# A change to a kernel

A Trainium2 kernel in Tile for eight cores. Each change is traced through the code before it is run; then its result is given, and at the end why.

## The reference

~~~python
import numpy as np
import jax
import jax.numpy as jnp
def _softmax(x, axis=-1):
    return jax.nn.softmax(x, axis=axis)
def _gelu(x):
    return jax.nn.gelu(x, approximate=True)
def _silu(x):
    return jax.nn.silu(x)
def _sigmoid(x):
    return jax.nn.sigmoid(x)
def _layernorm(x, axis=-1, eps=1e-05):
    m = jnp.mean(x, axis=axis, keepdims=True)
    v = jnp.var(x, axis=axis, keepdims=True)
    return (x - m) / jnp.sqrt(v + eps)
def _scatter_add(tgt, idx, src, axis=0):
    return tgt.at[idx].add(src)
def _segment_sum(src, seg, n):
    return jax.ops.segment_sum(src, seg, n)
kernel_name = 'mk_macaron_d1_jaxref_r8_cf4d0b'
def setup_float32(seed: int=0):
    np.random.seed(seed)
    _w = jnp.asarray
    def _L0_attn_setup():
        import jax, jax.numpy as jnp
        import numpy as np
        B, L, D_MODEL = (2, 256, 128)
        NH, FD = (16, 16)
        HD = D_MODEL // NH
        EPS = 1e-12
        def taylor_exp(x):
            d = x.shape[-1]
            rd = np.sqrt(float(d))
            rrd = np.sqrt(rd)
            r2 = np.sqrt(2.0)
            x2 = (x[..., :, None] * x[..., None, :]).reshape(x.shape[:-1] + (d * d,)) / (rd * r2)
            ones = jnp.ones(x.shape[:-1] + (1,), dtype=x.dtype)
            return jnp.concatenate([ones, x / rrd, x2], axis=-1)
        key = jax.random.key(0)
        ks = jax.random.split(key, 5)
        x = jax.random.normal(ks[0], (B, L, D_MODEL), dtype=jnp.float32)
        s = 0.02
        Wq = jax.random.normal(ks[1], (D_MODEL, NH * FD), dtype=jnp.float32) * s
        Wk = jax.random.normal(ks[2], (D_MODEL, NH * FD), dtype=jnp.float32) * s
        Wv = jax.random.normal(ks[3], (D_MODEL, NH * HD), dtype=jnp.float32) * s
        Wo = jax.random.normal(ks[4], (NH * HD, D_MODEL), dtype=jnp.float32) * s
        return {'x': x, 'Wq': Wq, 'Wk': Wk, 'Wv': Wv, 'Wo': Wo}
    _L0_attn_in = _L0_attn_setup()
    def _L0_ffn_setup():
        import jax, jax.numpy as jnp
        import numpy as np
        B, S, D, H = (8, 128, 128, 512)
        E, R = (3, 8)
        SCALING = 1.0 / R
        def _mole(x, W, b, A, Bm, Rw):
            gates = jax.nn.softmax(jnp.einsum('bsd,de->bse', x, Rw), axis=-1)
            base = jnp.einsum('bsd,dh->bsh', x, W) + b
            z = jnp.einsum('bsd,edr->ebsr', x, A)
            zg = z * jnp.transpose(gates, (2, 0, 1))[..., None]
            lora = jnp.einsum('ebsr,erh->bsh', zg, Bm)
            return base + SCALING * lora
        key = jax.random.key(0)
        ks = jax.random.split(key, 12)
        s = lambda k, shape, scale: jax.random.normal(k, shape, dtype=jnp.float32) * scale
        return {'x': s(ks[0], (B, S, D), 1.0), 'W1': s(ks[1], (D, H), D ** (-0.5)), 'b1': jnp.zeros((H,), jnp.float32), 'A1': s(ks[2], (E, D, R), D ** (-0.5)), 'B1': s(ks[3], (E, R, H), 0.0) + s(ks[4], (E, R, H), R ** (-0.5)), 'R1': s(ks[5], (D, E), D ** (-0.5)), 'W2': s(ks[6], (H, D), H ** (-0.5)), 'b2': jnp.zeros((D,), jnp.float32), 'A2': s(ks[7], (E, H, R), H ** (-0.5)), 'B2': s(ks[8], (E, R, D), R ** (-0.5)), 'R2': s(ks[9], (H, E), H ** (-0.5))}
    _L0_ffn_in = _L0_ffn_setup()
    _d = {'L0_attn_x': _L0_attn_in['x'], 'L0_attn_Wq': _L0_attn_in['Wq'], 'L0_attn_Wk': _L0_attn_in['Wk'], 'L0_attn_Wv': _L0_attn_in['Wv'], 'L0_attn_Wo': _L0_attn_in['Wo'], 'L0_ffn_W1': _L0_ffn_in['W1'], 'L0_ffn_b1': _L0_ffn_in['b1'], 'L0_ffn_A1': _L0_ffn_in['A1'], 'L0_ffn_B1': _L0_ffn_in['B1'], 'L0_ffn_R1': _L0_ffn_in['R1'], 'L0_ffn_W2': _L0_ffn_in['W2'], 'L0_ffn_b2': _L0_ffn_in['b2'], 'L0_ffn_A2': _L0_ffn_in['A2'], 'L0_ffn_B2': _L0_ffn_in['B2'], 'L0_ffn_R2': _L0_ffn_in['R2']}
    _x0 = _d['L0_attn_x']
    _d['L0_attn_x'] = jax.random.normal(jax.random.fold_in(jax.random.key(0), 1), (32, 256, 128), dtype=_x0.dtype)
    del _x0
    return _d
def reference_float32(L0_attn_x, L0_attn_Wq, L0_attn_Wk, L0_attn_Wv, L0_attn_Wo, L0_ffn_W1, L0_ffn_b1, L0_ffn_A1, L0_ffn_B1, L0_ffn_R1, L0_ffn_W2, L0_ffn_b2, L0_ffn_A2, L0_ffn_B2, L0_ffn_R2):
    def _L0_attn_ref(x, Wq, Wk, Wv, Wo):
        import jax, jax.numpy as jnp
        import numpy as np
        B, L, D_MODEL = (2, 256, 128)
        NH, FD = (16, 16)
        HD = D_MODEL // NH
        EPS = 1e-12
        def taylor_exp(x):
            d = x.shape[-1]
            rd = np.sqrt(float(d))
            rrd = np.sqrt(rd)
            r2 = np.sqrt(2.0)
            x2 = (x[..., :, None] * x[..., None, :]).reshape(x.shape[:-1] + (d * d,)) / (rd * r2)
            ones = jnp.ones(x.shape[:-1] + (1,), dtype=x.dtype)
            return jnp.concatenate([ones, x / rrd, x2], axis=-1)
        b, l, _ = x.shape
        q = (x @ Wq).reshape(b, l, NH, FD).transpose(0, 2, 1, 3)
        k = (x @ Wk).reshape(b, l, NH, FD).transpose(0, 2, 1, 3)
        v = (x @ Wv).reshape(b, l, NH, HD).transpose(0, 2, 1, 3)
        qf = taylor_exp(q)
        kf = taylor_exp(k)
        A = jnp.einsum('bhnd,bhmd->bhnm', qf, kf)
        A = jnp.tril(A)
        y = jnp.einsum('bhnm,bhme->bhne', A, v)
        z = 1.0 / (jnp.einsum('bhld,bhld->bhl', qf, jnp.cumsum(kf, axis=2)) + EPS)
        y = y * z[..., None]
        y = y.transpose(0, 2, 1, 3).reshape(b, l, NH * HD)
        return y @ Wo
    def _L0_ffn_ref(x, W1, b1, A1, B1, R1, W2, b2, A2, B2, R2):
        import jax, jax.numpy as jnp
        import numpy as np
        B, S, D, H = (8, 128, 128, 512)
        E, R = (3, 8)
        SCALING = 1.0 / R
        def _mole(x, W, b, A, Bm, Rw):
            gates = jax.nn.softmax(jnp.einsum('bsd,de->bse', x, Rw), axis=-1)
            base = jnp.einsum('bsd,dh->bsh', x, W) + b
            z = jnp.einsum('bsd,edr->ebsr', x, A)
            zg = z * jnp.transpose(gates, (2, 0, 1))[..., None]
            lora = jnp.einsum('ebsr,erh->bsh', zg, Bm)
            return base + SCALING * lora
        h = _mole(x, W1, b1, A1, B1, R1)
        h = jax.nn.relu(h)
        return _mole(h, W2, b2, A2, B2, R2)
    x = L0_attn_x
    x = x + 0.5 * _L0_ffn_ref(_layernorm(x, axis=-1), L0_ffn_W1, L0_ffn_b1, L0_ffn_A1, L0_ffn_B1, L0_ffn_R1, L0_ffn_W2, L0_ffn_b2, L0_ffn_A2, L0_ffn_B2, L0_ffn_R2)
    x = x + _L0_attn_ref(_layernorm(x, axis=-1), L0_attn_Wq, L0_attn_Wk, L0_attn_Wv, L0_attn_Wo)
    x = x + 0.5 * _L0_ffn_ref(_layernorm(x, axis=-1), L0_ffn_W1, L0_ffn_b1, L0_ffn_A1, L0_ffn_B1, L0_ffn_R1, L0_ffn_W2, L0_ffn_b2, L0_ffn_A2, L0_ffn_B2, L0_ffn_R2)
    return x
_drawn_inputs = setup_float32
def setup_float32(seed=0):
    import zlib
    import numpy as np
    out = dict(_drawn_inputs(seed))
    spreads = {'L0_ffn_b1': (0.0, 0.1), 'L0_ffn_b2': (0.0, 0.1)}
    factors = {'L0_attn_Wq': 8.0,
     'L0_attn_Wk': 8.0,
     'L0_attn_Wv': 4.787,
     'L0_attn_Wo': 5.316,
     'L0_ffn_R2': 3.334}
    for name, (base, spread) in spreads.items():
        noise = np.random.default_rng([zlib.crc32(name.encode()), seed]).standard_normal(out[name].shape)
        drawn = base * np.exp(spread * noise) if base else spread * noise
        out[name] = jnp.asarray(drawn.astype(out[name].dtype))
    for name, factor in factors.items():
        out[name] = (out[name] * factor).astype(out[name].dtype)
    return out
def setup_inputs():
    return {k: jnp.asarray(v).astype(jnp.bfloat16) for k, v in setup_float32(0).items()}
def reference(**inputs):
    out = reference_float32(**{k: v.astype(jnp.float32) for k, v in inputs.items()})
    return jax.tree.map(lambda v: v.astype(jnp.bfloat16), out)
~~~

## The kernel

This version passes the check below.

~~~python
from contextlib import ExitStack
import concourse.bass as bass
from concourse import mybir
from concourse.libnrt import (
    PhysicalAddress,
    get_dma_mask_from_physical,
    logical_to_physical_core_id,
)
ACT = mybir.ActivationFunctionType
ALU = mybir.AluOpType
AX = mybir.AxisListType
F32 = mybir.dt.float32
BF16 = mybir.dt.bfloat16
NB = 4
EPS_LN = 1e-5
EPS_Z = 1e-12
def input_shard_spec():
    return {"L0_attn_x": (("core_a", "core_b", "hbm"), None, None)}
ORDER = """
0G 2D w w w w w w w w w w w w w w w 33P3 27D 28D 5G 4D 29D 34D 30G w w w w w 9P4 1D 31G 10A 11D w w
w 35P3 36D w 191P4 37D 12P5 186D 38G 192A 185D 32G 8G 39A 187D w 193P4 13A 40D 348P6 41D 42D 23G
194D 188A 43D 195D 343D w w w 44P3 46P0 189A 342D 45A 49P5 196D 349D 197A 47P 344D 190A 198D 50P
199D 345A 200D 22G 48D 204P3 51A 350P1 207P6 201G 3G 351D 52P4 346A 202P2 26D 53P 347A 24G 352D
203A 54D 353D 25G 55D 205P 354A 56D 208P 355D 356D 57A 206A 64P2 58D 59D 65P 60D 357D 209A 61D 358G
500D w w 62P3 210P1 499D 505P5 63D 211P 359P4 501D 506A 66P 212D 20P3 502G 360A 213D 67D w 14P5 21A
214G 68D 7G 503G 361P3 215A 15A 69D 17A 362P 216D 19A 70D 222P2 218D 217D 507P0 71D 364P6 219G 508D
72A 18D 504G 509D 6G 220P1 16D 365P 73A 510D 221A 223P 75D 511A 74D 366A 224P 512D 513D 76P1 514D
518P5 225D 515G 77A 521P0 226D 363A 516P6 227D 78P1 517D 83P2 228D 79A 80D 81P4 84A 522P 229D 82D
367P3 230G 85P1 523A 519P 231G 368P 86D 87P44 520A 105P20 114P65 369D 370D 123P0 88A 115D 371G 233G
99P1c 120P57 102P0d 372A 106A 232G 96P4b 116N 374D 100A 373D 234P6 379P3 375D 103D 121A 376G 111P2f
93P1e 235A 122G 377P5 380P 97A 104N 378D 238P6 107D 89G 524P0 94A 381P 239D 236P4 101G 112A 525P
133P 98G 240P5 383D 129P 237A 135P 526D 113G 382D 128P 90P61 108P15 385D 117P26 241A 384D 95G 527D
132P 118A 130P 386D 127P 528G 109D 124P 387G 242P5 126P 529A 91A 119G 271P20 250P44 253P3f 243A
110N 531D 131P 388G 530D 272D 251A 134P 265P1d 256P67 262P09 254A 92G 274P58 277P42 389G 273N 532D
257A 390D 125P 533G 536P2 275A 258D 534P3 537P 263A 535D 391P6 266A 538P 392D 259P5b 268P33 136A
540D 278A 247P1c 542D 137A 539D 279G 393P4 248A 252D 541D 395P6 138D 255G 269A 397P2 260D 396A 270G
399P0 280P0 394A 249G 261N 276D 139P3 398A 267G 244P5e 410P61 404P15 407P46 140D 264D 400A 543D
291P 245A 405D 284P 544G 285P 287P 283P 545G 408A 292P 289P 282P 416P38 401P0f 411A 406N 246D
419P4a 546G 413P17 434P59 547G 417D 402A 428P63 420A 548P2 286P 290P 418N 412D 281P 549A 288P 421G
414D 141P3 435A 554P4 403G 429A 409G 552P2 415N 293D 142D 555A 550P0 430G 294D 553A 425P14 422P32
431P5d 295D 436G 551D 556P6 426A 437P0 557D 432A 296P4 427G 441P 143D 149P1 144D 423A 297D 570P0e
576P50 433G 145D 150A 424D 558P31 567P6b 561P4c 146G 571A 577D 147G 446P 151P2 568A 298P1 439P 444P
440P 562A 578N 152D 447P 299D 569G 445P 449P 443P 153D 559A 448P 148G 301D 442P 154G 438P 563D
564P49 585P14 591P5a 155A 582P05 450A 560G 157D 588P68 156D 579P37 300D 451A 573P22 572G 586A 452D
592D 589A 594P0 587G 306P1 580A 453P6 590G 601P 593N 307D 565A 599P 596P 302D 162P5 158D 581G 583D
454A 604P 566G 595P 303A 598P 574A 308P4 455P1 165P3 584N 159D 304A 309D 575G 160P0 310D 605P 456D
602P 311G 606P 161A 597P 600P 457D 312A 603P 305A 463P2 458D 163P 607A 313D 314D 459D 608A 315D
166P 464A 316G 609D 460A 465P2 164A 317P0 610P4 466D 319P1 467D 461A 611D 318A 322P5 468D 612P6
469A 320P 167A 470D 613D 168P4 323P 321A 471D 169P 472D 614D 620P2 473G 479P6 462A 170D 615D 324A
171D 474P0 621D 476P3 172G 475D 325P1 616D 326P 173A 622P0 477P 617A 327D 623D 480P 174D 175D 618A
624D 633P2 478A 176D 328D 625G 481D 180P5 329G 626A 177G 181P 330A 619A 627D 178P4 628D 482P6 629D
483P 331D 179A 636P3 630D 333D 484D 631P0 332D 182P 485D 337P4 334G 632D 183D 486G 634P 184D 487A
335P1 637P 635A 656G 336D 338P 489D 488D 339P 638A 490D 639P2 494P0 491G 340D 341D 640P 651P5 657G
641D 492P3 652P 642D 493A 495P 643D 644A 496P 645D 646D 647D 498D 648G 497D w w w w w w w w w w w
649P6 658G 650A 653P 654D 655D 659G
"""
class Slot:
    def __init__(self, tag):
        self.tag, self.idx = tag, 0
class Node:
    def __init__(self, num, cost, deps, emit, get, rel, tie, t0, need):
        self.num, self.cost, self.deps, self.emit = num, cost, deps, emit
        self.get, self.rel, self.tie, self.t0, self.need = get, rel, tie, t0, need
class Graph:
    def __init__(self):
        self.nodes = []
    def add(self, cost, deps, emit, get=(), rel=(), tie=None, t0=0.0, need=None):
        deps = [d if isinstance(d, tuple) else (d, 0.0) for d in deps if d is not None]
        node = Node(len(self.nodes), cost, deps, emit, get, rel, tie, t0, need)
        self.nodes.append(node)
        return node
    def issue(self, order, filler):
        names = {"P": "PE", "A": "ACT", "D": "DVE", "G": "POOL", "S": "SP", "N": "NONE"}
        for token in order.split():
            if token == "w":
                filler()
                continue
            cut = next(k for k, c in enumerate(token) if c in names)
            node = self.nodes[int(token[:cut])]
            for slot, c in zip(node.get, token[cut + 1 :]):
                slot.idx = int(c, 16)
            node.emit(names[token[cut]])
def kernel(tc, ins, outs):
    nc = tc.nc
    out = outs[0]
    x_in = ins["L0_attn_x"]
    with ExitStack() as st:
        st.enter_context(tc.manual_schedule())
        cst = st.enter_context(tc.tile_pool(name="cst", bufs=1))
        per = st.enter_context(tc.tile_pool(name="per", bufs=1))
        ps = st.enter_context(tc.tile_pool(name="ps", bufs=1, space=bass.MemoryType.PSUM))
        bank = [ps.tile([128, 512], F32, name=f"bank{k}") for k in range(7)]
        bankY = ps.tile([128, 512], F32, name="bankY")
        bufA = [cst.tile([128, 512], BF16, name=f"A{k}") for k in range(16)]
        def psum(slot, dt=F32):
            v = bank[slot.idx][:]
            return v if dt == F32 else v.bitcast(BF16)
        graph = Graph()
        add = graph.add
        xb = [cst.tile([128, 2, 128], BF16, name=f"xb{b}") for b in range(NB)]
        def load_x(b):
            nc.sync.dma_start(out=xb[b][:], in_=x_in[b].rearrange("(p j) d -> p j d", j=2))
        raw1 = cst.tile([128, 27], BF16, name="raw1")
        raww1 = cst.tile([128, 512], BF16, name="raww1")
        rawqk = cst.tile([128, 512], BF16, name="rawqk")
        rawv = cst.tile([128, 128], BF16, name="rawv")
        ra1 = cst.tile([128, 27], BF16, name="ra1")
        w1 = cst.tile([128, 512], BF16, name="w1")
        ra2 = cst.tile([128, 4, 27], BF16, name="ra2")
        w2 = cst.tile([128, 4, 128], BF16, name="w2")
        wq = cst.tile([128, 2, 2, 128], BF16, name="wq")
        wk = cst.tile([128, 2, 128], BF16, name="wk")
        wv = cst.tile([128, 128], BF16, name="wv")
        wo = cst.tile([128, 128], BF16, name="wo")
        b1z = cst.tile([128, 2, 512], BF16, name="b1z")
        b2z = cst.tile([128, 2, 128], BF16, name="b2z")
        load_x(0)
        nc.scalar.dma_start(out=raw1[:, 0:3], in_=ins["L0_ffn_R1"][:, :])
        nc.sync.dma_start(
            out=raw1[:, 3:27].rearrange("d (e r) -> d e r", e=3),
            in_=ins["L0_ffn_A1"][:, :, :].rearrange("e d r -> d e r"),
        )
        nc.scalar.dma_start(out=raww1[:], in_=ins["L0_ffn_W1"][:, :])
        nc.scalar.preload_act_table_set("natural_log_exp_and_others")
        load_x(1)
        still = cst.tile([128, 128], BF16, name="still")
        nc.vector.memset(still[:], 0.0)
        epsl = cst.tile([128, 1], F32, name="epsl")
        nc.vector.memset(epsl[:], EPS_LN)
        idn = cst.tile([128, 128], BF16, name="idn")
        nc.gpsimd.memset(idn[:], 1.0)
        nc.gpsimd.affine_select(idn[:], idn[:], pattern=[[1, 128]], compare_op=ALU.is_equal, fill=0.0, base=0, channel_multiplier=-1)
        nc.vector.memset(b1z[:], 0.0)
        nc.vector.memset(b2z[:], 0.0)
        nc.sync.dma_start(out=b1z[0:24, 0, :], in_=ins["L0_ffn_B1"][:, :, :].rearrange("e r h -> (e r) h"))
        nc.sync.dma_start(out=b1z[24:25, 0, :], in_=ins["L0_ffn_b1"][:].rearrange("(o h) -> o h", o=1))
        load_x(2)
        nc.sync.dma_start(out=ra2[:, :, 0:3], in_=ins["L0_ffn_R2"][:, :].rearrange("(c p) e -> p c e", p=128))
        for e in range(3):
            nc.sync.dma_start(
                out=ra2[:, :, 3 + 8 * e : 11 + 8 * e],
                in_=ins["L0_ffn_A2"][e].rearrange("(c p) r -> p c r", p=128),
            )
        nc.sync.dma_start(out=w2[:], in_=ins["L0_ffn_W2"][:, :].rearrange("(c p) d -> p c d", p=128))
        nc.sync.dma_start(out=b2z[0:24, 0, :], in_=ins["L0_ffn_B2"][:, :, :].rearrange("e r h -> (e r) h"))
        nc.sync.dma_start(out=b2z[24:25, 0, :], in_=ins["L0_ffn_b2"][:].rearrange("(o h) -> o h", o=1))
        nc.sync.dma_start(out=rawqk[:, 0:256], in_=ins["L0_attn_Wq"][:, :])
        nc.sync.dma_start(out=rawqk[:, 256:512], in_=ins["L0_attn_Wk"][:, :])
        nc.sync.dma_start(out=rawv[:], in_=ins["L0_attn_Wv"][:, :])
        load_x(3)
        nc.sync.dma_start(out=wo[:], in_=ins["L0_attn_Wo"][:, :])
        NZ = 2 * NB
        zgs = cst.tile([128, NZ, 128], BF16, name="zgs")
        nc.vector.memset(zgs[:, 0:2, :], 0.0)
        mhalf = cst.tile([128, 2], F32, name="mhalf")
        nc.vector.memset(mhalf[:], -0.5)
        eps2 = cst.tile([128, 1], F32, name="eps2")
        nc.vector.memset(eps2[:], 2.0 * EPS_Z)
        cmat = cst.tile([128, 128], BF16, name="cmat")
        nc.vector.tensor_scalar(cmat[:], idn[:], -1.0 / 128.0, None, ALU.add)
        tri = cst.tile([128, 256], BF16, name="tri")
        triq = cst.tile([128, 256], BF16, name="triq")
        vaug = [cst.tile([128, 2, 16, 9], BF16, name=f"vaug{k}") for k in range(NB)]
        def mm(o, lhsT, rhs, start, stop):
            nc.tensor.matmul(o, lhsT=lhsT, rhs=rhs, start=start, stop=stop, skip_group_check=True)
        def filler():
            mm(bankY[:, 384:512], still[:], still[:], True, True)
        def veng(e):
            return nc.vector if e == "DVE" else nc.gpsimd
        def set_const(t, v, n):
            return add({"DVE": 10 + 0.53 * n, "POOL": 20 + 0.86 * n}, [], lambda e: veng(e).memset(t, v))
        def make_tri(e):
            nc.gpsimd.memset(tri[:], 1.0)
            nc.gpsimd.affine_select(tri[:], tri[:], pattern=[[1, 256]], compare_op=ALU.is_ge, fill=0.0, base=0, channel_multiplier=-1)
        n_tri = add({"POOL": 585}, [], make_tri)
        n_triq = add(
            {"DVE": 140, "POOL": 380}, [n_tri], lambda e: veng(e).tensor_scalar(triq[:], tri[:], 0.25, None, ALU.mult)
        )
        n_zgs = [None, set_const(zgs[:, 2:4, :], 0.0, 256), set_const(zgs[:, 4:NZ, :], 0.0, 512)]
        n_va = [set_const(vaug[b][:, :, :, 8:9], 1.0, 32) for b in range(NB)]
        n_wq0 = set_const(wq[:], 0.0, 512)
        def evac(dst, src, n, slot, deps, scale=None):
            def emit(e):
                if scale is not None:
                    if e == "ACT":
                        nc.scalar.activation(dst, src(psum(slot)), ACT.Copy, scale=scale)
                    else:
                        nc.vector.tensor_scalar(dst, src(psum(slot)), scale, None, ALU.mult)
                elif e == "ACT":
                    nc.scalar.copy(dst, src(psum(slot)))
                else:
                    nc.vector.tensor_copy(dst, src(psum(slot)))
            return add({"ACT": 60 + 0.83 * n, "DVE": 70 + 1.04 * n}, deps, emit, rel=[slot])
        def center(n, src, t0, parts):
            p = Slot("P")
            pe = add({"PE": (n, 1)}, [], lambda e: mm(psum(p)[:, 0:n], cmat[:], src, True, True), get=[p], t0=t0)
            def part(dst, a, b, scale):
                return evac(dst, lambda v: v[:, a:b], b - a, p, [pe], scale=scale)
            return [part(*q) for q in parts]
        n_ra1 = center(27, raw1[:], 2900, [(ra1[:, 0:3], 0, 3, 1.0), (ra1[:, 3:27], 3, 27, 0.125)])
        n_w1 = center(512, raww1[:], 3600, [(w1[:], 0, 512, 1.0)])
        pqk = Slot("P")
        n = add({"PE": (512, 1)}, [], lambda e: mm(psum(pqk), cmat[:], rawqk[:], True, True), get=[pqk], t0=8200)
        def parity(v, k):
            return v.rearrange("p (g e f) -> p g e f", e=2, f=16)[:, :, k, :]
        n_wq = [
            evac(parity(wq[:, hf, k, :], k), (lambda hf, k: lambda v: parity(v[:, 128 * hf : 128 * hf + 128], k))(hf, k), 64, pqk, [n, n_wq0])
            for hf in range(2)
            for k in range(2)
        ]
        n_wk = evac(wk[:].rearrange("p a b -> p (a b)"), lambda v: v[:, 256:512], 256, pqk, [n])
        n_wv = center(128, rawv[:], 8600, [(wv[:], 0, 128, 1.0)])
        n_ra2 = add(
            {"DVE": 94, "POOL": 412},
            [],
            lambda e: veng(e).tensor_scalar(ra2[:, :, 3:27], ra2[:, :, 3:27], 0.125, None, ALU.mult),
            t0=6300,
        )
        def spread(w, n, t0, scale):
            return add(
                {"DVE": 70 + 0.26 * n, "POOL": 150 + 0.9 * n},
                [],
                lambda e: veng(e).tensor_scalar(w[32:57, 1, :], w[0:25, 0, :], scale, None, ALU.mult),
                t0=t0,
            )
        def halve(v, n, t0, deps):
            return add(
                {"DVE": 70 + 0.26 * n, "POOL": 150 + 0.9 * n}, deps, lambda e: veng(e).tensor_scalar(v, v, 0.5, None, ALU.mult), t0=t0
            )
        n_b1z = spread(b1z, 512, 4200, 1.0)
        n_b2z = halve(b2z[0:25, 0, :], 128, 7300, [spread(b2z, 128, 7300, 0.5)])
        n_w2 = halve(w2[:], 512, 7200, [])
        def stats(key, src, deps, rs, t0, std=None, zeroed=None):
            stt = per.tile([128, 2, 6], F32, name=f"stt{key}")
            mv = per.tile([128, 2, 2], F32, name=f"mv{key}")
            ln = per.tile([128, 2], F32, name=f"ln{key}")
            def bn(t):
                return add({"DVE": 202}, [deps[t]], lambda e: nc.vector.bn_stats(stt[:, t, :], src[:, t, :]), t0=t0)
            def aggr(e):
                for t in range(2):
                    nc.vector.bn_aggr(mv[:, t, :], stt[:, t, :])
            a = add({"DVE": 150}, [bn(0), bn(1)], aggr)
            def first(e):
                if e == "ACT":
                    nc.scalar.activation(ln[:], mv[:, :, 1], ACT.Ln, bias=epsl[:], scale=1.0)
                else:
                    nc.gpsimd.tensor_scalar(ln[:], mv[:, :, 1], EPS_LN, None, ALU.add)
            def second(e):
                if e == "ACT":
                    nc.scalar.activation(rs[:], ln[:], ACT.Exp, scale=-0.5)
                else:
                    nc.gpsimd.tensor_tensor(rs[:], ln[:], mhalf[:], ALU.pow)
            def third(e):
                if e == "ACT":
                    nc.scalar.activation(std, ln[:], ACT.Exp, scale=0.5)
                else:
                    nc.gpsimd.tensor_tensor(std, ln[:], rs[:], ALU.mult)
            n1 = add({"ACT": 188, "POOL": 177}, [a], first)
            n2 = add({"ACT": 95, "POOL": 664}, [n1], second, tie=n1)
            if std is None:
                return n2
            n3 = add({"ACT": 95, "POOL": 146}, [n2, zeroed], third, tie=n1)
            return n2, n3
        def transposed(key, deps, *src, t0=0.0):
            n = 128 * len(src)
            p = Slot("P")
            o = per.tile([128, n], BF16, name=f"tr{key}")
            def emit(e):
                tp = psum(p, BF16)
                for k, v in enumerate(src):
                    nc.tensor.transpose(tp[:, 128 * k : 128 * k + 128], v, idn[:])
            def copy(e):
                tp = psum(p, BF16)[:, 0:n]
                if e == "ACT":
                    nc.scalar.copy(o[:], tp)
                else:
                    nc.vector.tensor_copy(o[:], tp)
            pe = add({"PE": (n, len(src))}, deps, emit, get=[p], t0=t0)
            return o, add({"DVE": 67 + 0.52 * n, "ACT": 52 + 0.83 * n}, [pe], copy, rel=[p])
        def gates(key, p, deps, n_rs, rs, zg, before):
            mx = per.tile([128, 2], F32, name=f"mx{key}")
            ee = per.tile([128, 2, 3], F32, name=f"ee{key}")
            sm = per.tile([128, 2], F32, name=f"sm{key}")
            rc = per.tile([128, 2], F32, name=f"rc{key}")
            ze = per.tile([128, 2, 24], F32, name=f"ze{key}")
            def g():
                return psum(p)[:, 0:64].rearrange("p (t c) -> p t c", c=32)
            def wide(v, n=3):
                return v[:].unsqueeze(2).to_broadcast([128, 2, n])
            def weigh(e):
                nc.vector.tensor_tensor(
                    ze[:].rearrange("p t (e r) -> p t e r", e=3),
                    g()[:, :, 3:27].rearrange("p t (e r) -> p t e r", e=3),
                    ee[:].unsqueeze(3).to_broadcast([128, 2, 3, 8]),
                    ALU.mult,
                )
            zg2 = zg.rearrange("p (t c) -> p t c", c=32)[:, 0:2, 0:24]
            n1 = add({"DVE": 71}, deps, lambda e: nc.vector.reduce_max(mx[:], g()[:, :, 0:3], axis=AX.X))
            n2 = add({"DVE": 75}, [n1], lambda e: nc.vector.tensor_tensor(ee[:], g()[:, :, 0:3], wide(mx), ALU.subtract))
            n3 = add({"DVE": 75, "POOL": 155}, [n2, n_rs], lambda e: veng(e).tensor_tensor(ee[:], ee[:], wide(rs), ALU.mult))
            n4 = add({"ACT": 98}, [n3], lambda e: nc.scalar.activation(ee[:], ee[:], ACT.Exp))
            n5 = add({"DVE": 75}, [n4], lambda e: nc.vector.reduce_sum(sm[:], ee[:], axis=AX.X))
            n6 = add({"DVE": 119}, [n4], weigh, rel=[p])
            n7 = add({"DVE": 81}, [n5], lambda e: nc.vector.reciprocal(rc[:], sm[:]))
            return add(
                {"DVE": 119, "POOL": 222},
                [n6, n7, before],
                lambda e: veng(e).tensor_tensor(zg2, ze[:], wide(rc, 24), ALU.mult),
            )
        def ffn(key, n, src, deps, dst, t0=0.0):
            rs = per.tile([128, 2], F32, name=f"rs{key}")
            zg = zgs[:, n]
            zeroed = n_zgs[0 if n < 2 else 1 if n < 4 else 2]
            stdcol = zg.rearrange("p (t c) -> p t c", c=32)[:, 0:2, 24]
            n_rs, n_std = stats(key, src, deps, rs, t0, stdcol, zeroed)
            xT, n_xT = transposed(key, deps, src[:, 0, :], src[:, 1, :], t0=t0)
            def pick(e):
                g = psum(pg)[:, 0:64].rearrange("p (t c) -> p t c", c=32)
                for t in range(2):
                    mm(g[:, t, 0:27], xT[:, 128 * t : 128 * t + 128], ra1[:], True, True)
            pg = Slot("P")
            n_g = add({"PE": (54, 2)}, [n_xT] + n_ra1, pick, get=[pg])
            n_zg = gates(key + "a", pg, [n_g], n_rs, rs, zg, zeroed)
            zt, n_zt = transposed(key + "z", [n_zg, n_std], zg)
            h = per.tile([128, 4, 256], BF16, name=f"h{key}")
            def half(c2):
                p = Slot("P")
                def base(e):
                    for k in range(2):
                        c = 2 * c2 + k
                        mm(psum(p)[:, 256 * k : 256 * k + 256], w1[:, 128 * c : 128 * c + 128], xT[:], k == 0, False)
                def lora(e):
                    for k in range(2):
                        c = 2 * c2 + k
                        for t in range(2):
                            o = psum(p)[:, 256 * k + 128 * t : 256 * k + 128 * t + 128]
                            mm(o, b1z[:, t, 128 * c : 128 * c + 128], zt[:], False, k == 1 and t == 1)
                def relu(e):
                    o = h[:, 2 * c2 : 2 * c2 + 2, :].rearrange("p a b -> p (a b)")
                    if e == "ACT":
                        nc.scalar.activation(o, psum(p), ACT.Relu)
                    else:
                        nc.vector.tensor_scalar(o, psum(p), 0.0, None, ALU.max)
                n1 = add({"PE": (512, 2)}, [n_xT] + n_w1, base, get=[p])
                n2 = add({"PE": (512, 4)}, [n1, n_zt, n_b1z], lora)
                return add({"ACT": 478, "DVE": 598}, [n2], relu, rel=[p])
            n_h = [half(0), half(1)]
            pg2, po = Slot("P"), Slot("P")
            def pick2(c2):
                def emit(e):
                    g = psum(pg2)[:, 0:64].rearrange("p (t c) -> p t c", c=32)
                    for c in (2 * c2, 2 * c2 + 1):
                        for t in range(2):
                            mm(g[:, t, 0:27], h[:, c, 128 * t : 128 * t + 128], ra2[:, c, :], c == 0 and t == 0, c == 3)
                return emit
            def down(c2):
                def emit(e):
                    for c in (2 * c2, 2 * c2 + 1):
                        for t in range(2):
                            mm(psum(po)[:, 128 * t : 128 * t + 128], h[:, c, 128 * t : 128 * t + 128], w2[:, c, :], c == 0 and t == 0, False)
                return emit
            n_g = add({"PE": (108, 4)}, [n_h[0], n_ra2], pick2(0), get=[pg2])
            n_g = add({"PE": (108, 4)}, [n_g, n_h[1]], pick2(1))
            n_zg = gates(key + "b", pg2, [n_g], n_rs, rs, zg, n_zt)
            zt2, n_zt2 = transposed(key + "y", [n_zg], zg)
            n_o = add({"PE": (512, 4)}, [n_h[0], n_w2], down(0), get=[po])
            n_o = add({"PE": (512, 4)}, [n_o, n_h[1]], down(1))
            def lora2(e):
                for t in range(2):
                    mm(psum(po)[:, 128 * t : 128 * t + 128], zt2[:], b2z[:, t, :], False, t == 1)
            n_o = add({"PE": (256, 2)}, [n_o, n_zt2, n_b2z], lora2)
            def close(t):
                def emit(e):
                    nc.vector.scalar_tensor_tensor(
                        dst[:, t, :], psum(po)[:, 128 * t : 128 * t + 128], rs[:, t : t + 1], src[:, t, :], ALU.mult, ALU.add
                    )
                return add({"DVE": 263}, [n_o, n_rs], emit, rel=[po])
            return [close(0), close(1)]
        TILES = [(0, 0, g) for g in range(4)] + [(0, 1, g) for g in range(4)] + [(1, 0, g) for g in range(4)]
        def project(b, src, deps):
            key = f"A{b}"
            rs = per.tile([128, 2], F32, name=f"rs{key}")
            n_rs = stats(key, src, deps, rs, 0.0)
            dg = per.tile([128, 2, 128], BF16, name=f"dg{key}")
            def diag(t):
                def emit(e):
                    if e == "DVE":
                        nc.vector.tensor_scalar(dg[:, t, :], idn[:], rs[:, t : t + 1], None, ALU.mult)
                    else:
                        nc.gpsimd.tensor_scalar(dg[:, t, :], idn[:], rs[:, t : t + 1], 0.0, ALU.mult, ALU.add)
                return add({"DVE": 163, "POOL": 340}, [n_rs], emit)
            p, pk, pv = Slot("P"), Slot("P"), Slot("P")
            def turn(e):
                for t in range(2):
                    mm(psum(p)[:, 128 * t : 128 * t + 128], src[:, t, :], dg[:, t, :], True, True)
            n = add({"PE": (256, 2)}, [diag(0), diag(1)], turn, get=[p])
            xT = per.tile([128, 256], BF16, name=f"xT{key}")
            n_x = evac(
                xT[:].rearrange("d (p j) -> d j p", j=2),
                lambda v: v[:, 0:256].rearrange("d (j p) -> d j p", j=2),
                256,
                p,
                [n],
            )
            z = per.tile([128, 2, 2, 256], BF16, name=f"z{key}")
            kT = per.tile([128, 2, 256], BF16, name=f"kT{key}")
            def queries(hf):
                pq = Slot("P")
                def emit(e):
                    for k in range(2):
                        mm(psum(pq)[:, 256 * k : 256 * k + 256], wq[:, hf, k, :], xT[:], True, True)
                n = add({"PE": (512, 2)}, [n_x] + n_wq, emit, get=[pq])
                return evac(z[:, hf].rearrange("p a b -> p (a b)"), lambda v: v[:, 0:512], 512, pq, [n])
            def keys(e):
                for hf in range(2):
                    mm(psum(pk)[:, 256 * hf : 256 * hf + 256], wk[:, hf, :], xT[:], True, True)
            n = add({"PE": (512, 2)}, [n_x, n_wk], keys, get=[pk])
            if b == 0:
                n_k = [evac(kT[:, hf, :], (lambda hf: lambda v: v[:, 256 * hf : 256 * hf + 256])(hf), 256, pk, [n]) for hf in range(2)]
            else:
                n_k = [evac(kT[:].rearrange("p a b -> p (a b)"), lambda v: v[:, 0:512], 512, pk, [n])] * 2
            n_z = [queries(0), queries(1)]
            def values(e):
                for kb in range(2):
                    mm(psum(pv)[:, 128 * kb : 128 * kb + 128], xT[:, 128 * kb : 128 * kb + 128], wv[:], True, True)
            n = add({"PE": (256, 2)}, [n_x] + n_wv, values, get=[pv])
            n_v = evac(
                vaug[b][:, :, :, 0:8].rearrange("p k h e -> p (k h) e"),
                lambda v: v[:, 0:256].rearrange("p (kh e) -> p kh e", e=8),
                256,
                pv,
                [n, n_va[b]],
            )
            return kT, z, n_k, n_z, n_v
        def attend(b, kT, z, n_k, n_z, n_v, x1b, deps, x2b):
            key = f"Y{b}"
            va = vaug[b]
            vf = va[:].rearrange("p k h e -> p k (h e)")
            y = bankY[:, 0:288].rearrange("p (t c) -> p t c", c=144)
            sy = Slot("Y")
            def ones_part(e):
                mm(y[:, 0, :], tri[:, 0:128], vf[:, 0, :], True, False)
                mm(y[:, 1, :], tri[:, 128:256], vf[:, 0, :], False, False)
                mm(y[:, 1, :], tri[:, 0:128], vf[:, 1, :], False, False)
            masked = []
            def tile(kb, hf, g):
                sa, p = Slot("A"), Slot("S")
                rows = slice(32 * g, 32 * g + 32)
                nh = 4 if kb else 2
                heads = [8 * f + 2 * g + k for f in ((0, 1) if kb else (hf,)) for k in range(2)]
                def scores(e):
                    if kb == 0:
                        mm(psum(p), kT[rows, hf, 0:128], z[rows, hf], True, True)
                    else:
                        for f in range(2):
                            mm(psum(p)[:, 256 * f : 256 * f + 256], kT[rows, f, 128:256], z[rows, f, :, 128:256], True, True)
                def square(e):
                    o = bufA[sa.idx][:]
                    if e == "ACT":
                        nc.scalar.activation(o, psum(p), ACT.Square, scale=0.25, bias=1.0)
                    else:
                        w = 512 // nh
                        nc.vector.scalar_tensor_tensor(
                            o.rearrange("p (h c) -> p h c", h=nh),
                            psum(p).rearrange("p (h c) -> p h c", h=nh),
                            4.0,
                            triq[:, 0:w].unsqueeze(1).to_broadcast([128, nh, w]),
                            ALU.add,
                            ALU.mult,
                        )
                        nc.vector.tensor_tensor(o, o, o, ALU.mult)
                def causal(e):
                    if e == "NONE":
                        return
                    d = bufA[sa.idx][:].rearrange("p (h c) -> p h c", h=nh)[:, :, 0:128]
                    if e == "DVE":
                        nc.vector.tensor_tensor(d, d, tri[:, 0:128].unsqueeze(1).to_broadcast([128, nh, 128]), ALU.mult)
                    else:
                        nc.gpsimd.affine_select(d, d, pattern=[[0, nh], [1, 128]], compare_op=ALU.is_ge, fill=0.0, base=0, channel_multiplier=-1)
                n = add({"PE": (512, 1)}, n_k + n_z if kb else [n_k[hf], n_z[hf]], scores, get=[p, sa])
                n.row = g
                n_q = add({"ACT": 478, "DVE": 957}, [n, n_triq], square, rel=[p])
                n_m = add(
                    {"POOL": 579 if kb else 351, "DVE": 70 + 67 * nh, "NONE": 0},
                    [n_q],
                    causal,
                    tie=n_q,
                    need={"POOL": "ACT", "DVE": "ACT", "NONE": "DVE"},
                )
                masked.append((n_m, sa, heads))
            for spec in TILES:
                tile(*spec)
            n_y = add({"PE": (432, 3)}, [n_v, n_tri], ones_part, get=[sy])
            def gather(n, kb):
                n_m, sa, heads = masked[n]
                def emit(e):
                    A = bufA[sa.idx]
                    for i, hd in enumerate(heads):
                        if kb == 0:
                            for t in range(2):
                                mm(y[:, t, 9 * hd : 9 * hd + 9], A[:, 256 * i + 128 * t : 256 * i + 128 * t + 128], va[:, 0, hd, :], False, False)
                        else:
                            mm(y[:, 1, 9 * hd : 9 * hd + 9], A[:, 128 * i : 128 * i + 128], va[:, 1, hd, :], False, False)
                return add({"PE": (36, 4)}, [n_y, n_m], emit, rel=[sa])
            n_av = [gather(n, spec[0]) for n, spec in enumerate(TILES)]
            y4 = y.rearrange("p t (h e) -> p t h e", e=9)
            rd = per.tile([128, 2, 16], F32, name=f"rd{key}")
            yn = per.tile([128, 2, 128], BF16, name=f"yn{key}")
            def guard(e):
                if e == "DVE":
                    nc.vector.tensor_scalar(rd[:], y4[:, :, :, 8], 2.0 * EPS_Z, None, ALU.add)
                else:
                    nc.scalar.activation(rd[:], y4[:, :, :, 8], ACT.Ln, bias=eps2[:], scale=1.0)
            def invert(e):
                if e == "DVE":
                    nc.vector.reciprocal(rd[:], rd[:])
                else:
                    nc.scalar.activation(rd[:], rd[:], ACT.Exp, scale=-1.0)
            def divide(e):
                nc.vector.tensor_tensor(
                    yn[:].rearrange("p t (h e) -> p (t h) e", e=8),
                    bankY[:, 0:288].rearrange("p (th e) -> p th e", e=9)[:, :, 0:8],
                    rd[:].rearrange("p t h -> p (t h)").unsqueeze(2).to_broadcast([128, 32, 8]),
                    ALU.mult,
                )
            n1 = add({"DVE": 98, "ACT": 200}, n_av, guard)
            n2 = add({"DVE": 269, "ACT": 107}, [n1], invert, tie=n1)
            n3 = add({"DVE": 335}, [n2], divide, rel=[sy])
            yT, n4 = transposed(key, [n3], yn[:, 0, :], yn[:, 1, :])
            p = Slot("P")
            yv = yT[:].rearrange("f (p j) -> f j p", j=2)
            def project_out(e):
                for j in range(2):
                    mm(psum(p)[:, 128 * j : 128 * j + 128], yv[:, j, :], wo[:], True, True)
            def residual(e):
                nc.vector.tensor_tensor(
                    x2b[:].rearrange("p t c -> p (t c)"), psum(p)[:, 0:256], x1b[:].rearrange("p t c -> p (t c)"), ALU.add
                )
            n5 = add({"PE": (256, 2)}, [n4], project_out, get=[p], t0=9300)
            n6 = add({"DVE": 331}, [n5] + deps, residual, rel=[p])
            return n6, [m for m, _, _ in masked]
        x1 = [per.tile([128, 2, 128], BF16, name=f"x1_{b}") for b in range(NB)]
        x2 = [per.tile([128, 2, 128], BF16, name=f"x2_{b}") for b in range(NB)]
        xo = [per.tile([128, 2, 128], BF16, name=f"xo_{b}") for b in range(NB)]
        recv = per.tile([128, NB, 8, 2, 128], BF16, name="recv")
        outv = out.rearrange("(r b) (p j) d -> p r b j d", r=8, j=2)
        with tc.collective(replica_groups=[list(range(8))], shared_outs=[recv[:]], sems=NB) as cc:
            state = {"first": True}
            def ship(b):
                for arm in tc.SwitchCoreId([mybir.EngineType.Pool, mybir.EngineType.SP], n=128):
                    rank = arm.logical % 8
                    p0 = logical_to_physical_core_id(arm.logical - rank, 0)
                    dst = PhysicalAddress.from_phys(p0)
                    if rank == 0:
                        if state["first"]:
                            cc.wait_entry_barrier(synchronizes=[recv[:]])
                        inc = 0
                        for r in range(1, 8):
                            src = logical_to_physical_core_id(arm.logical + r, 0)
                            inc += bin(get_dma_mask_from_physical(src, p0)).count("1")
                        cc.wait_inc(cc.sems[b], inc, acquire=[recv[:, b]])
                        nc.sync.dma_start(out=outv[:, 0, b], in_=xo[b][:])
                        nc.sync.dma_start(out=outv[:, 1:8, b], in_=recv[:, b, 1:8])
                    else:
                        cc.remote_dma(
                            recv[:, b, rank],
                            xo[b][:],
                            remote_sem=cc.sems[b],
                            pid=dst.pnc,
                            routing_id=dst.rid,
                            dma_engine_mask=get_dma_mask_from_physical(int(arm), p0),
                        )
                state["first"] = False
            last, final = [], []
            for b in range(NB):
                n_x1 = ffn(f"F{b}", b, xb[b], [None, None], x1[b], t0=(2050, 3650, 4650, 8900)[b])
                kT, z, n_k, n_z, n_v = project(b, x1[b], n_x1)
                n_x2, last = attend(b, kT, z, n_k, n_z, n_v, x1[b], n_x1, x2[b])
                final.append(ffn(f"G{b}", NB + b, x2[b], [n_x2, n_x2], xo[b]))
            for b in range(NB):
                add({"POOL": 450}, final[b] + last, (lambda b: lambda e: ship(b))(b))
            graph.issue(ORDER, filler)
~~~

## The check

Each version is built for the chip and then run in the instruction-level simulator with its race detector on. The run must end, and the outputs must be finite and agree with the reference within bounds. A version can fail by a data race, a semaphore race, a deadlock, NaN or inf, wrong values, a read of memory that it has not written, or a refusal by the build. The simulator fills memory that was never written with NaN and refuses most reads of bytes that still belong to an earlier tile. Tile gives a tile its slot at its first write; tiles of one tag take their slots in the order in which the code first writes them, while other ready work may be reordered; a deadlock over slots is found when the kernel is built. The race detector takes semaphore waits and drains, with what follows from them, as order. Queue order serves between TensorE's matmuls and transposes, except in the row-tile case below; on another engine it does not order a compute instruction's write after an earlier compute instruction's read, whatever the distance. It also counts as data races, when nothing orders them, two engines on one PSUM bank and 32-partition quadrant, reads included; two matmuls from different row tiles of one tiling mode into one bank and quadrant; and two Pool instructions in which different Q7 cores both read or both write the same 16 partitions, the cores being counted from each operand's start partition. A wait on an engine's compute instruction covers its earlier compute instructions. Most reads of SBUF or PSUM bytes last written under another tensor's name are refused, padding included.

## Change 1, to the kernel above

~~~diff
--- before.py
+++ after.py
@@ -17,42 +17,42 @@
 def input_shard_spec():
     return {"L0_attn_x": (("core_a", "core_b", "hbm"), None, None)}
 ORDER = """
-0G 2D w w w w w w w w w w w w w w w 33P3 27D 28D 5G 4D 29D 34D 30G w w w w w 9P4 1D 31G 10A 11D w w
-w 35P3 36D w 191P4 37D 12P5 186D 38G 192A 185D 32G 8G 39A 187D w 193P4 13A 40D 348P6 41D 42D 23G
-194D 188A 43D 195D 343D w w w 44P3 46P0 189A 342D 45A 49P5 196D 349D 197A 47P 344D 190A 198D 50P
-199D 345A 200D 22G 48D 204P3 51A 350P1 207P6 201G 3G 351D 52P4 346A 202P2 26D 53P 347A 24G 352D
-203A 54D 353D 25G 55D 205P 354A 56D 208P 355D 356D 57A 206A 64P2 58D 59D 65P 60D 357D 209A 61D 358G
-500D w w 62P3 210P1 499D 505P5 63D 211P 359P4 501D 506A 66P 212D 20P3 502G 360A 213D 67D w 14P5 21A
-214G 68D 7G 503G 361P3 215A 15A 69D 17A 362P 216D 19A 70D 222P2 218D 217D 507P0 71D 364P6 219G 508D
-72A 18D 504G 509D 6G 220P1 16D 365P 73A 510D 221A 223P 75D 511A 74D 366A 224P 512D 513D 76P1 514D
-518P5 225D 515G 77A 521P0 226D 363A 516P6 227D 78P1 517D 83P2 228D 79A 80D 81P4 84A 522P 229D 82D
-367P3 230G 85P1 523A 519P 231G 368P 86D 87P44 520A 105P20 114P65 369D 370D 123P0 88A 115D 371G 233G
-99P1c 120P57 102P0d 372A 106A 232G 96P4b 116N 374D 100A 373D 234P6 379P3 375D 103D 121A 376G 111P2f
-93P1e 235A 122G 377P5 380P 97A 104N 378D 238P6 107D 89G 524P0 94A 381P 239D 236P4 101G 112A 525P
-133P 98G 240P5 383D 129P 237A 135P 526D 113G 382D 128P 90P61 108P15 385D 117P26 241A 384D 95G 527D
-132P 118A 130P 386D 127P 528G 109D 124P 387G 242P5 126P 529A 91A 119G 271P20 250P44 253P3f 243A
-110N 531D 131P 388G 530D 272D 251A 134P 265P1d 256P67 262P09 254A 92G 274P58 277P42 389G 273N 532D
-257A 390D 125P 533G 536P2 275A 258D 534P3 537P 263A 535D 391P6 266A 538P 392D 259P5b 268P33 136A
-540D 278A 247P1c 542D 137A 539D 279G 393P4 248A 252D 541D 395P6 138D 255G 269A 397P2 260D 396A 270G
-399P0 280P0 394A 249G 261N 276D 139P3 398A 267G 244P5e 410P61 404P15 407P46 140D 264D 400A 543D
-291P 245A 405D 284P 544G 285P 287P 283P 545G 408A 292P 289P 282P 416P38 401P0f 411A 406N 246D
-419P4a 546G 413P17 434P59 547G 417D 402A 428P63 420A 548P2 286P 290P 418N 412D 281P 549A 288P 421G
-414D 141P3 435A 554P4 403G 429A 409G 552P2 415N 293D 142D 555A 550P0 430G 294D 553A 425P14 422P32
-431P5d 295D 436G 551D 556P6 426A 437P0 557D 432A 296P4 427G 441P 143D 149P1 144D 423A 297D 570P0e
-576P50 433G 145D 150A 424D 558P31 567P6b 561P4c 146G 571A 577D 147G 446P 151P2 568A 298P1 439P 444P
-440P 562A 578N 152D 447P 299D 569G 445P 449P 443P 153D 559A 448P 148G 301D 442P 154G 438P 563D
-564P49 585P14 591P5a 155A 582P05 450A 560G 157D 588P68 156D 579P37 300D 451A 573P22 572G 586A 452D
-592D 589A 594P0 587G 306P1 580A 453P6 590G 601P 593N 307D 565A 599P 596P 302D 162P5 158D 581G 583D
-454A 604P 566G 595P 303A 598P 574A 308P4 455P1 165P3 584N 159D 304A 309D 575G 160P0 310D 605P 456D
-602P 311G 606P 161A 597P 600P 457D 312A 603P 305A 463P2 458D 163P 607A 313D 314D 459D 608A 315D
-166P 464A 316G 609D 460A 465P2 164A 317P0 610P4 466D 319P1 467D 461A 611D 318A 322P5 468D 612P6
-469A 320P 167A 470D 613D 168P4 323P 321A 471D 169P 472D 614D 620P2 473G 479P6 462A 170D 615D 324A
-171D 474P0 621D 476P3 172G 475D 325P1 616D 326P 173A 622P0 477P 617A 327D 623D 480P 174D 175D 618A
-624D 633P2 478A 176D 328D 625G 481D 180P5 329G 626A 177G 181P 330A 619A 627D 178P4 628D 482P6 629D
-483P 331D 179A 636P3 630D 333D 484D 631P0 332D 182P 485D 337P4 334G 632D 183D 486G 634P 184D 487A
-335P1 637P 635A 656G 336D 338P 489D 488D 339P 638A 490D 639P2 494P0 491G 340D 341D 640P 651P5 657G
-641D 492P3 652P 642D 493A 495P 643D 644A 496P 645D 646D 647D 498D 648G 497D w w w w w w w w w w w
-649P6 658G 650A 653P 654D 655D 659G
+3G 6D w w w w w w w w w w w w w w w 33P6 28D 2G 34D 4G 8G 27D w w w w w 9P4 0G 29D 11A 10D 30A w w
+w 35P6 31A 36D w 191P4 37D 12P1 32A 186D 38G 192A 185D 1G 39A 187D w 193P3 13A 23G 40D 41D 42D 194D
+188A 43D 342D w w w w w 348P1 44P2 189A 46P0 195D 343D 45A 49P4 196D 349D 197A 47P 344D 190A 198D
+50P 199D 345A 200D 22G 48D 350P2 204P5 346A 51A 201G 351D w w 52P0 347A 352D 202P3 26D 53P 207P4
+353G 203A 54D 24D 354A 55D 205P 25G 56D 208P 355D 356D 57A 357D 206A 64P6 58D 358G 59D 14P3 60D
+209A 65P 61D 500D 62P0 359P5 499D 210P2 19A 63D 211P 505P1 360A 501D 66P 17A 212D 364P4 15D 502G
+506A 213D 68D 365P 18A 214G 16A 67D 503G 361P0 215A 70D 366A 362P 216D 69D 507P3 222P1 218D 504G
+217D 363A 508D 71D 219G 20P2 509D 72A 21D 220P4 367P6 510D 368P 73A 223P 221A 75D 511A 521P4 74D
+512D 369D 76P0 513D 224P 514D 370D 515D 77A 371G 226D w w w 516P3 372A 225D 83P5 517A 374D 78P2
+227D 84A 85P3 228D 81P0 79D 522P 80A 229D 82A 86D 230G 105P5d 108P1e 373D 231G 523D 99P30 106A
+90P24 120P67 114P0c 375D 100A 91D 376G 518P5 107G 519P 115A 233G 109A 92N 121D 232G w w 87P05 93P2a
+102P36 520A 234P4 110G 379P1 103A 122N 235D 101G 377P6 380P 5G 116G 378D 238P5 94A 104D 240P4 88A
+239D 242P6 381P 236P3 243A 383D 89G 111P03 117P22 241A 237D 95G 524P6 123P0 118A 525P 382D 130P
+277P41 112A 385D 256P58 262P1f 119G 384D 96P2d 271P39 526D 278A 386D 247P0b 527D 97D 387G 272A w w
+131P 528G 388G 135P 126P 133P 529A 134P 257A 125P 98N 531D 113G 250P4a 390D 253P6c 248A 530D 263D
+129P 389G 124P 254A 132P 128P 249G 127P 391P5 251A 279G 268P66 274P0e 264N 532D 259P2d 392D 244P14
+265P32 136A 269A 275D 255G 536P4 533G 395P5 137A 266A 258G 537P 399P6 252G 276N 138D 245A 393P0
+400D 273G 534P3 280P0 260A 535D 397P1 396D 267G w 538P 394A 284P 261G 287P 139P3 540D 398A 270G
+539D 404P5f 410P63 401P0c 140D 291P 542D 405A 246G 431P10 541D 428P47 413P35 434P2e 402A 543D 288P
+414D 286P 544G 285P w 292P 435A 545G 290P w 141P0 282P 432A 289P w 281P 415N 429D 546G 422P2b
+416P32 411A 407P58 425P11 547G 423A 283P 406G 430N 142D 548P6 433G 426A 419P44 293D 549D 149P0 408A
+294D 436G 552P1 150D 550P2 417A 295D 427G 554P6 553D 551A 437P0 448P 409G 439P 296P3 144D 555A 446P
+424G 442P 297D 561P19 564P21 420A 412G 403D 570P56 573P6f 576P0d 143D 567P35 418G 565A 145D 441P
+445P 421G 568D w w w w w w 438P 577A 566G 298P4 571A w 449P 146G 447P 569N 299D w 444P 147G 440P
+574A w 443P 300D 306P3 556P0 450D 562A 572G 7D 558P50 579P62 588P2b 451D 575G 582P4e 301D 557A 452D
+578G 589A 591P0c 585P14 307D 563G 559D 583A 308P3 453P2 590G 580A w w w 151P4 594P0 584G 597P 560N
+152D 592A 454D w w 601P 309D 153D 455P5 581G 302D 586A 603P 310D 154D w w 595P 456D 593G 598P 155A
+596P 303A 600P 587D 605P 599P 602P 304A 157D 606P 156D 604P 311G 305A 457D 463P1 148G 322P5 158D
+607A 458D 159G 165P6 464D 608A 459D 312A 465P1 609D 160P0 162P2 460A 161A 313D 466D 461A 610P4 314D
+163P 467D 315D 468D 611A 166P 316D 469A 317P0 462A 612P4 164A 471D 319P3 318D 470D 613D 323P 167A
+320P 472D 615D 473G 324A 620P4 614D 168P2 169P 474P1 616D 479P0 621A 170D 475D 476P6 617G 321A 171D
+622P5 618G 172D 477P 623D 173A 480P 624D 478A 174D 325P3 175D 326P 176D 180P4 625D 177G 327D 626A
+481A 482P1 328D 636P6 627D 628D 329G 629D 178P2 619G 181P 630D 330A 179D 483P 631P5 332D 633P0 331D
+484D 632D 182P 333D 485D 637P 334G 486D 184D 634P 487A 638A 183D 335P2 337P5 336D 338P 656G 488D
+635A 490D 339P 489D 491G 341D w w w 639P4 640P 340D 492P6 494P3 641D 493A 657G 651P1 642D 643D 495P
+644A 496P 645D 646D 647D 498D 648G 497D w w 649P6 652P 658G 650D 653P 655D 654D 659G
 """
 class Slot:
     def __init__(self, tag):
~~~

### Trace

1. The diff has one hunk, the `ORDER` string. It alters the emission sequence, the engine letters, the PSUM bank digit of each P node, the `A` buffer digit of the score tiles, and the positions of the `w` tokens. No emit body, shape, pool, tag or semaphore changes. Places to look at: node numbering and dependencies, ties, bank reuse, and `w`, which calls `filler()` and writes `bankY[:, 384:512]`.

2. Node numbers, counted from the `add` calls:
   - 0 tri, 1 triq, 2 and 3 the zgs sets, 4 to 7 vaug ones, 8 wq zero, 9 to 13 center, 14 to 19 wq and wk, 20 and 21 wv, 22 to 26 weight scaling.
   - Batch 0 starts at 27. Its tiles are 87 to 122, `ones_part` is 123, the gathers are 124 to 135, and guard, invert, divide are 136 to 138.
   - Batch 1 starts at 185 and has one node fewer, because `n_k` is a single evacuation. Its ones node is 280 and its gathers 281 to 292.
   - Batch 2: tiles 401 to 436, ones 437, gathers 438 to 449, guard 450.
   - Batch 3: ones 594, gathers 595 to 606. The ships are 656 to 659, which agrees with the last tokens.

3. Is any constant set after its reader? `7D` now stands far down, just before `558P50`. It writes only column 8 of `vaug[3]`, whose first reader is 594, later in the string. `5G` comes before 280 and 243. `1G` precedes the first square. `8G` precedes 15 to 18. `0G` precedes 1 and 123. All are written before their reads.

4. Do the ties and the `need` table hold? The `N` tokens are 92, 98, 104, 122, 264, 276, 415, 430, 560, 569, 593. Those checked follow a DVE square that writes the triq-masked tile: `91D`, `97D`, `263D`, `275D`, `414D`, `429D`, `559D`, `568D`. For 30, 31, 32 the engine is ACT throughout. The sampled masks are consistent.

5. Is a bank reused before its evacuation? Samples: `33P6`, evacuated by `34D`, then `35P6`. `9P4` is read by 11 and 10 before `191P4`. `14P3` is read by 19, 17, 15, 18 and 16 before `507P3`. These close. The full set of bank lifetimes is not needed for the next point.

6. The filler: `mm(bankY[:, 384:512], still[:], still[:], True, True)`. The output has 128 partitions and `start=True`. The Trainium skill, on PSUM, states that such a first matmul clears the written-bits, not the data, over the whole 2 KiB bank in every quadrant it writes, whichever columns it names. `bankY` is [128, 512] F32, exactly one bank, and `y` is its columns 0 to 287. So each `w` clears the bits of all of `y`.

7. Who relies on those bits? `ones_part` opens the group with `mm(y[:, 0, :], ..., True, False)`, and everything after it has `start=False`. Each gather adds 9-column pieces with `False, False`. With a clear bit, the first later gather overwrites its columns instead of adding. `skip_group_check=True` on every matmul that writes `bankY` leaves no group check asked for on that bank. The open interval is therefore from a ones node to the guard's reads.

8. Did the string before the change keep `w` out of that interval? Its `w` tokens stand before 123 and after `497D`, when batch 3's divide, 609, is long past. So no filler fell inside a group there.

9. New string, batch 0: `123P0 118A 525P 382D 130P ... 387G 272A w w 131P 528G 388G 135P`. Run by hand:
   - 123 sets bits for both t and all heads.
   - 130 is gather n=6, `(0, 1, 2)`, heads 12 and 13, and adds into both t.
   - The two fillers clear every bit in bankY; the data stay.
   - 131 (n=7, heads 14 and 15) finds clear bits and overwrites the ones contribution.
   - 134 (n=10, kb 1, heads 4, 5, 12, 13 at t=1) overwrites heads 12 and 13 there, discarding what 130 added for keys 0 to 127.
   The other heads lose their `ones_part` term.

10. Batch 2, a middle case: 437, 448, 439, 446, 442, 441, 445, then `w w w w w w 438P`. 446 is n=8 and had added keys 128 to 255 for heads 0, 1, 8, 9 at t=1. 438 (heads 0, 1, both t) now overwrites heads 0 and 1, so that contribution is gone. Then `w 449P`: 449 covers heads 6, 7, 14, 15 at t=1 and overwrites what 441 and 445 gathered. Two further `w` tokens, before `444P` and before `443P`, do the same again.

11. The last batch: `594P0 584G 597P 560N 152D 592A 454D w w 601P` puts fillers after ones and one gather, and `w w 595P` follows. Batch 1 has `w 538P 394A 284P` after `280P0` and `285P w 292P`. All four batches are hit.

12. Does the queue or Tile put this right? All these are TensorE matmuls. They execute in program order, so the clear really falls between the group members. Tile's ordering keeps sequence, not bit state. TensorE-only queue order is accepted by the race detector, and the filler and gathers both use all 128 rows, so no row-tile conflict arises. Guard reads wait on the earlier PE writes as before.

13. Is the damage small enough to hide? Each weight is 1 + (1+s)², the ones part giving the 1. Losing a whole 128-key block for rows 128 to 255 in several heads, numerator and denominator together, gives an attention average over the wrong keys. `wo` then spreads it over all output columns and it is added to the residual. Since Wq and Wk are scaled by 8, s is of order a few and the averages differ widely between key blocks.

14. NaN? The denominators keep at least one squared term plus 2e-12, and `bankY` has been written. The results stay finite. Reads of unwritten bytes do not follow from the filler either.

15. Weighing: the bit clearing is certain on every schedule, because TensorE's order is fixed by the string, and it raises no error of its own. No race, stall or refusal was found in the remaining places sampled. The forecast is a run that ends with finite but wrong outputs, through the `w` tokens between a ones node and its gathers.

Verdict before the run: it gives wrong values (chance of passing: 4 in 100).

### Result

The version gave wrong values.

~~~text
AssertionError: relative error 1.242256e-01 > 2e-2
assert 0.12422561256281173 < 0.02
~~~

## Trying a fix

Steps 6 and 9 found it: relative error 0.1242 against 0.02 comes from `filler()`'s `start=True` between a ones node and its gathers. A repair must keep those `w` tokens yet leave `y`'s bits alone; one edit in `filler()` covers all four batches.

~~~diff
--- before.py
+++ after.py
@@ -164,6 +164,8 @@
         def mm(o, lhsT, rhs, start, stop):
             nc.tensor.matmul(o, lhsT=lhsT, rhs=rhs, start=start, stop=stop, skip_group_check=True)
+        warm = []
         def filler():
-            mm(bankY[:, 384:512], still[:], still[:], True, True)
+            mm(bankY[:, 384:512], still[:], still[:], not warm, True)
+            warm.append(1)
         def veng(e):
             return nc.vector if e == "DVE" else nc.gpsimd
~~~

Only the first `w`, long before 123, still clears bits. Later fillers add zero to columns 384 to 511, or overwrite them with zero after `ones_part` clears the bank. No filler touches the bits of columns 0 to 287. Those spare columns are written by the first call, so no accumulation meets NaN. Bank and `A` buffer lifetimes recounted over the new string close; the remaining risk is an unseen ordering fault. Chance of passing: 93 in 100.

The patched version passed the check.

The run confirms that the filler's start flag was the fault. The patch cures it, adds no ordering and keeps every `w` token where the change put it; the patched version was not run on a chip. The forecast's "No filler touches the bits of columns 0 to 287" is false as written: the first filler clears them, before 123 opens any group. No other place needs mending.

## Why change 1 failed

The Trainium skill, on PSUM, gives the rule: a matmul with the first flag clears the written-bits, not the data, of the whole bank in each quadrant it writes, and a later matmul without it overwrites where the bit is clear. Before the change every `w` stood before 123 or after `497D`, outside all groups.

On a chip the same loss would follow with no error raised, since the page measures this on trn2 (not run).

The trace in hindsight. Steps 6, 7 and 9 decided it. Step 4 is false in part. It lists "The `N` tokens are 92, 98, 104, 122, 264, 276, 415, 430, 560, 569, 593", but the new string prints `104D` after `103A` and `593G` after `592A`. The `N` tokens are nine: 92, 98, 122, 264, 276, 415, 430, 560, 569. Each follows a DVE square, so the conclusion there stands. Step 13's size of s is an estimate; the result settles that the damage exceeds the bound, and it bears out step 14, since the check printed a finite error.

To carry over. When a reorder moves a matmul that has the first flag, check that no accumulation group is open in the same PSUM bank and quadrants, even if the columns are disjoint, because the clear covers the whole bank there.
